# A change to a kernel

A Trainium2 kernel in Tile for eight cores. Each change is traced through the code before it is run; then its result is given, and at the end why.

## The inputs

From the reference program:

~~~python
kernel_name = 'mk_macaron_d1_jaxref_r8_6e2d94'
~~~

The reference program's inputs, by name, type and shape, before any split over the cores:

~~~text
L0_attn_x: bfloat16 [1, 2048, 128]
L0_attn_norm1_w: bfloat16 [128]
L0_attn_norm1_b: bfloat16 [128]
L0_attn_norm2_w: bfloat16 [128]
L0_attn_norm2_b: bfloat16 [128]
L0_attn_wq: bfloat16 [128, 128]
L0_attn_wk: bfloat16 [128, 128]
L0_attn_wv: bfloat16 [128, 128]
L0_attn_wo: bfloat16 [128, 128]
L0_attn_w1: bfloat16 [512, 128]
L0_attn_b1: bfloat16 [512]
L0_attn_w2: bfloat16 [128, 512]
L0_attn_b2: bfloat16 [128]
L0_attn_ls1: bfloat16 [128]
L0_attn_ls2: bfloat16 [128]
L0_ffn_Wr: bfloat16 [128, 8]
L0_ffn_Wu: bfloat16 [7, 128, 512]
L0_ffn_Wg: bfloat16 [7, 128, 512]
L0_ffn_Wd: bfloat16 [7, 512, 128]
L0_ffn_Wu_s: bfloat16 [128, 512]
L0_ffn_Wg_s: bfloat16 [128, 512]
L0_ffn_Wd_s: bfloat16 [512, 128]
~~~

## The kernel

This version passes the check below.

~~~python
import numpy as np
import concourse.bass as bass
import concourse.tile as tile
from concourse import mybir
from concourse.kernels.custom_comms.mesh import tile_mesh_allgather_device
F = mybir.dt.float32
B = mybir.dt.bfloat16
H = mybir.dt.float16
I32 = mybir.dt.int32
ACT = mybir.ActivationFunctionType
OP = mybir.AluOpType
AX = mybir.AxisListType
EPS = 1e-5
WINDOW = 125
CAP = 64
NS = 7 * CAP
RT8 = float(np.sqrt(8.0))
def input_shard_spec():
    return {"L0_attn_x": (None, ("core_a", "core_b", "hbm"), None)}
def _consts():
    import ml_dtypes
    i = np.arange(128)
    ident = np.eye(128)
    ustrict = (i[:, None] < i[None, :]).astype(np.float64)
    rm = np.zeros((128, 128))
    for e in range(128):
        j = e % 8
        if j < 4:
            rm[e + 4, e] = -1.0
        else:
            rm[e - 4, e] = 1.0
    own = ((i[None, :] - i[:, None] >= 0) & (i[None, :] - i[:, None] < WINDOW)).astype(np.float64)
    prev = ((i[None, :] + 128 - i[:, None]) < WINDOW).astype(np.float64)
    hd = i // 8
    before = (hd // 4) * 4 + (hd % 4 + 3) % 4
    bdrot = (hd[:, None] == before[None, :]).astype(np.float64)
    c1 = np.concatenate([ident, ustrict], 1).astype(ml_dtypes.bfloat16)
    c2 = np.concatenate([rm, own, prev, bdrot], 1).astype(ml_dtypes.bfloat16)
    qm = ((i[:, None] % 32) // 8 == np.arange(4)[None, :]).astype(np.float64)
    even = (qm[:, 0] + qm[:, 2])[:, None]
    c0, n0 = 75.0 * RT8 / 8.0, -1.02 / 8.0
    odd = 1.0 - even
    cf = np.concatenate([i[:, None], qm, even, odd, c0 * even, c0 * odd, n0 * even, n0 * odd, 0 * even + 1e-12], 1).astype(np.float32)
    inv = 1.0 / 10000.0 ** (np.arange(0, 8, 2) / 8.0)
    tab = np.zeros((8, 128, 642), np.float64)
    tabh = np.zeros((8, 128, 256), np.float64)
    for c in range(8):
        t = np.arange(256) + c * 256
        f = t[None, :] * inv[i % 4][:, None]
        fh = (t[None, 0:128] - 128) * inv[i % 4][:, None]
        tabh[c] = np.concatenate([np.cos(fh), np.sin(fh)], 1)
        tab[c, :, 0:256] = np.cos(f)
        tab[c, :, 256:512] = np.sin(f)
        tab[c, :, 512:640] = prev * (1.0 if c > 0 else 0.0)
        tab[c, :, 640:642] = 1.0 if c > 0 else 0.0
    return c1, c2, cf, tab.astype(np.float16), tabh.astype(np.float16)
class K:
    pass
def rsqrt(k, out, v, eps):
    k.nc.vector.tensor_scalar(out, v, eps, None, OP.add)
    k.nc.gpsimd.tensor_tensor(out, out, k.mhalf[:, 0:out.shape[1]], OP.pow)
def early_stats(k, src):
    nc = k.nc
    nc.vector.bn_stats(k.st[:, 1, :], src)
    nc.vector.bn_aggr(k.mv[:, 1, :], k.st[:, 1, :])
    rsqrt(k, k.r[:, 1:2], k.mv[:, 1, 1:2], EPS)
class Warm:
    def __init__(self, k):
        self.k, self.t = k, k.pp.tile([128, 512], F, name="warm", tag="a")
    def __call__(self, n):
        for _ in range(n):
            self.k.nc.tensor.matmul(self.t[:, 0:128], lhsT=self.k.ones[:], rhs=self.k.ones[:], start=True, stop=True)
class Acc:
    def __init__(self, nc):
        self.nc, self.start = nc, True
    def __call__(self, out, lhsT, rhs, stop=False):
        self.nc.tensor.matmul(out, lhsT=lhsT, rhs=rhs, start=self.start, stop=stop, skip_group_check=True)
        self.start = False
def moe(k, src, last, hooks, warm):
    nc, tc, wp, pp, dp = k.nc, k.tc, k.wp, k.pp, k.dp
    sfx = "_m2" if last else "_m1"
    def hook(n):
        if n in hooks:
            hooks[n]()
    st, mv, r = k.st, k.mv, k.r
    z = dp.tile([128, 2, 128], B, name="z" + sfx)
    m = dp.tile([128, 2], F, name="m" + sfx)
    mb = m[:].unsqueeze(2).broadcast_to([128, 2, 8])
    oh = dp.tile([128, 2, 8], B, name="oh" + sfx)
    def stats(b):
        nc.vector.bn_stats(st[:, b, :], src[:, b, :])
        nc.vector.bn_aggr(mv[:, b, :], st[:, b, :])
    def onehot():
        nc.vector.reduce_max(m[:], L[:], axis=AX.X)
        nc.vector.tensor_tensor(oh[:], L[:], mb, OP.is_ge)
    def zn(b):
        nc.vector.tensor_scalar(z[:, b, :], k.x2p[b] if last else src[:, b, :], mv[:, b, 0:1], r[:, b:b + 1], OP.subtract, OP.mult)
    def zt(b):
        nc.tensor.transpose(zp[:, b * 128:(b + 1) * 128], z[:, b, :], k.ident)
    zp = pp.tile([128, 256], B, name="zp", tag="b")
    R = pp.tile([128, 2, 8], F, name="R", tag="b")
    nc.tensor.matmul(R[:], lhsT=k.ones[0:1, :], rhs=k.base[0:1, 0:2, :], start=True, stop=False)
    if last:
        L = k.L
        onehot()
        zn(1)
        nc.vector.bn_stats(st[:, 0, :], k.x2p[0])
    else:
        tp = pp.tile([128, 256], B, name="tpb", tag="b")
        xT = dp.tile([128, 256], B, name="xTb")
        for b in range(2):
            nc.tensor.transpose(tp[:, b * 128:(b + 1) * 128], src[:, b, :], k.ident)
        warm(4)
        stats(0)
        stats(1)
        rsqrt(k, r[:], mv[:, :, 1], EPS)
        hook("router")
        nc.vector.tensor_copy(xT[:], tp[:])
        L = pp.tile([128, 2, 8], F, name="L", tag="b")
        for b in range(2):
            nc.tensor.matmul(L[:, b, :], lhsT=xT[:, b * 128:(b + 1) * 128], rhs=k.Wr_hi[:], start=True, stop=False)
            nc.tensor.matmul(L[:, b, :], lhsT=xT[:, b * 128:(b + 1) * 128], rhs=k.Wr_lo[:], start=False, stop=True)
        warm(3)
        onehot()
    nc.tensor.matmul(R[:], lhsT=k.ustrict, rhs=oh[:], start=False, stop=False)
    nc.tensor.matmul(R[:, 1, :], lhsT=k.ones[:], rhs=oh[:, 0, :], start=False, stop=True)
    warm(11 if last else 3)
    sl = dp.tile([128, 2, 8], F, name="sl" + sfx)
    slot = dp.tile([128, 2], F, name="slot" + sfx)
    ta = dp.tile([128, 2, 8], F, name="ta" + sfx)
    tb = dp.tile([128, 2, 8], F, name="tb" + sfx)
    P = dp.tile([128, 2, NS], B, name="P" + sfx)
    slot_h = dp.tile([128, 2], H, name="sloth" + sfx)
    zT = dp.tile([128, 256], B, name="zT" + sfx)
    srow = pp.tile([128, 256], F, name="srow", tag="b")
    xg = [pp.tile([128, w], F, name="xg", tag="b") for w in (4 * CAP, 3 * CAP)]
    xs = dp.tile([128, NS], B, name="xs" + sfx)
    def pm(lo, hi):
        for b in range(2):
            nc.vector.tensor_scalar(P[:, b, lo:hi], k.iota_h[:, lo:hi], slot[:, b:b + 1], None, OP.is_equal)
    def gather(i):
        lo, hi = ((0, 4 * CAP), (4 * CAP, NS))[i]
        for b in range(2):
            nc.tensor.matmul(xg[i][:], lhsT=z[:, b, :], rhs=P[:, b, lo:hi], start=(b == 0), stop=(b == 1))
    if last:
        nc.vector.tensor_tensor(sl[:], oh[:], R[:], OP.mult)
        nc.vector.bn_aggr(mv[:, 0, :], st[:, 0, :])
        nc.vector.tensor_reduce(slot[:], sl[:], axis=AX.X, op=OP.add)
        rsqrt(k, r[:, 0:1], mv[:, 0, 1:2], EPS)
        nc.vector.tensor_tensor(ta[:], mb, L[:], OP.subtract)
        zt(1)
        warm(4)
        pm(0, 4 * CAP)
        zn(0)
        zt(0)
    else:
        zn(0)
        zt(0)
        nc.vector.tensor_tensor(sl[:], oh[:], R[:], OP.mult)
        zn(1)
        zt(1)
        warm(4)
        nc.vector.tensor_reduce(slot[:], sl[:], axis=AX.X, op=OP.add)
        nc.vector.tensor_tensor(ta[:], mb, L[:], OP.subtract)
        pm(0, 4 * CAP)
    nc.scalar.copy(zT[:], zp[:])
    gather(0)
    pm(4 * CAP, NS)
    gather(1)
    nc.vector.tensor_copy(slot_h[:], slot[:])
    nc.gpsimd.tensor_tensor(ta[:], ta[:], r[:].unsqueeze(2).broadcast_to([128, 2, 8]), OP.mult)
    nc.scalar.copy(xs[:, 0:4 * CAP], xg[0][:])
    if last:
        for b in range(2):
            nc.scalar.copy(src[:, b, :], k.x2p[b])
    nc.scalar.activation(tb[:], ta[:], ACT.Tanh, scale=0.5)
    nc.vector.tensor_copy(xs[:, 4 * CAP:], xg[1][:])
    hs = dp.tile([128, 4, 256], B, name="hs" + sfx)
    tiles = {}
    def shA(cc):
        ag, au = tiles["s", cc] = [pp.tile([128, 512], F, name="a", tag="a") for _ in range(2)]
        for a, W in ((ag, k.Wg_s), (au, k.Wu_s)):
            for c in range(2):
                nc.tensor.matmul(a[:, c * 256:(c + 1) * 256], lhsT=W[:, 2 * cc + c::4], rhs=zT[:], start=True, stop=True)
    def shS(cc):
        ag, au = tiles["s", cc]
        s = dp.tile([128, 512], B, name="s" + sfx, tag="s", bufs=3)
        nc.scalar.activation(s[:], ag[:], ACT.Silu)
        nc.vector.scalar_tensor_tensor(hs[:, 2 * cc:2 * cc + 2, :].rearrange("p c t -> p (c t)"), s[:], 0.5, au[:], OP.mult, OP.mult)
    shA(0)
    nc.gpsimd.tensor_scalar(ta[:], tb[:], 1.0, None, OP.add)
    nc.gpsimd.tensor_scalar(tb[:], tb[:], -1.0, 1.0, OP.mult, OP.add)
    nc.vector.reciprocal(ta[:], ta[:])
    nc.gpsimd.tensor_tensor(ta[:], ta[:], tb[:], OP.mult)
    shS(0)
    shA(1)
    for b in range(2):
        nc.tensor.matmul(srow[:, b * 128:(b + 1) * 128], lhsT=slot_h[:, b:b + 1].broadcast_to([128, 128]), rhs=k.ident, start=True, stop=True)
    p = dp.tile([128, 2], F, name="p" + sfx)
    nc.vector.tensor_reduce(p[:], ta[:], axis=AX.X, op=OP.add)
    ph = dp.tile([128, 2], H, name="ph" + sfx)
    with nc.allow_low_precision(reason="weight of a bf16 operand"):
        nc.vector.reciprocal(ph[:], p[:])
    shS(1)
    srow_h = dp.tile([128, 256], H, name="srowh" + sfx)
    nc.scalar.copy(srow_h[:], srow[:])
    PT = dp.tile([128, 4, 256], B, name="PT" + sfx)
    tok = (lambda b: slice(b, None, 2)) if last else (lambda b: slice(b * 128, (b + 1) * 128))
    y = dp.tile([128, 4, 128], B, name="y" + sfx)
    ps = dp.tile([128, 4], F, name="psl" + sfx)
    pq = pp.tile([128, 4], F, name="pq", tag="b")
    yps = [pp.tile([128, 2, 128], F, name="yp", tag="b") for _ in range(2)]
    acc = pp.tile([128, 2, 128], F, name="acc", tag="b")
    add = Acc(nc)
    hts = {}
    NE = (2, 2, 2, 1)
    if last:
        k.oh2 = oh
    else:
        k.oh1 = oh
    def eA(g):
        ag, au = tiles["e", g] = [pp.tile([128, 512], F, name="a", tag="a") for _ in range(2)]
        for a, W in ((ag, k.Wg), (au, k.Wu)):
            for i in range(NE[g]):
                e = 2 * g + i
                for c in range(4):
                    o = (i * 4 + c) * CAP
                    nc.tensor.matmul(a[:, o:o + CAP], lhsT=W[:, e, c::4], rhs=xs[:, e * CAP:(e + 1) * CAP], start=True, stop=True)
    def eS(g):
        (ag, au), w = tiles["e", g], NE[g] * CAP
        s = dp.tile([128, 512], B, name="s" + sfx, tag="s", bufs=3)
        nc.scalar.activation(s[:, 0:4 * w], ag[:, 0:4 * w], ACT.Silu)
        h = hts[g] = dp.tile([128, 512], B, name="h" + sfx, tag="h", bufs=3)
        nc.vector.tensor_tensor(h[:, 0:4 * w], s[:, 0:4 * w], au[:, 0:4 * w], OP.mult)
    def eD(g):
        for i in range(NE[g]):
            for c in range(4):
                o = (i * 4 + c) * CAP
                nc.tensor.matmul(yps[g % 2][i * CAP:(i + 1) * CAP, g // 2, :], lhsT=hts[g][:, o:o + CAP], rhs=k.Wd[:, 2 * g + i, c, :], start=(c == 0), stop=(c == 3))
    def eY(g):
        w = NE[g] * CAP
        nc.scalar.activation(y[0:w, g, :], yps[g % 2][0:w, g // 2, :], ACT.Copy, scale=ps[0:w, g:g + 1])
    def eC(g):
        w = NE[g] * CAP
        for b in range(2):
            add(acc[:, b, :], PT[0:w, g, tok(b)], y[0:w, g, :], stop=(g == 3))
    def ePT(g):
        w = NE[g] * CAP
        eng = nc.gpsimd if g else nc.vector
        eng.tensor_scalar(PT[0:w, g, :], srow_h[0:w, :], float(g * 128), k.iota_p[0:w, 0:1], OP.subtract, OP.is_equal)
    eA(0)
    for gg in range(4):
        for b in range(2):
            ww = min(128, NS - 128 * gg)
            nc.tensor.matmul(pq[0:ww, gg:gg + 1], lhsT=P[:, b, gg * 128:gg * 128 + ww], rhs=ph[:, b:b + 1], start=(b == 0), stop=(b == 1))
    eA(1)
    eS(0)
    nc.vector.tensor_copy(ps[:, 0:3], pq[:, 0:3])
    nc.vector.tensor_copy(ps[0:64, 3:4], pq[0:64, 3:4])
    for g in range(4):
        ePT(g)
    def shD(b):
        for c in range(4):
            add(acc[:, b, :], hs[:, c, tok(b)], k.Wd_s[:, c, :])
    shD(0)
    eS(1)
    eA(2)
    eD(0)
    eS(2)
    eY(0)
    shD(1)
    eA(3)
    eD(1)
    eS(3)
    if last:
        for b in range(2):
            for q in range(2):
                add(acc[64 * q:64 * q + 64, b, :], k.ident_f[:, b::2], src[:, q, :])
    else:
        add(acc[:], k.ident, src[:])
        hook("prep")
    eC(0)
    eY(1)
    eD(2)
    eY(2)
    eC(1)
    eD(3)
    eY(3)
    eC(2)
    if last:
        flags(k)
    eC(3)
    return acc
def flags(k):
    nc, dp = k.nc, k.dp
    cnt = k.pp.tile([128, 48], F, name="cnt", tag="b")
    nc.tensor.matmul(cnt[:], lhsT=k.ones[0:1, :], rhs=k.lim[:], start=True, stop=False)
    for i, oh in enumerate((k.oh1, k.oh2)):
        for b in range(2):
            nc.tensor.matmul(cnt[:, 8 * i:8 * i + 8], lhsT=k.ones[:], rhs=oh[:, b, :], start=False, stop=False)
    nc.tensor.matmul(cnt[:, 16:48], lhsT=k.ones[:], rhs=k.bad, start=False, stop=True)
    fl = dp.tile([128, 2], F, name="fl")
    flb = dp.tile([128, 2], B, name="flb")
    nc.vector.tensor_reduce(fl[:, 0:1], cnt[:, 0:16], axis=AX.X, op=OP.add)
    nc.vector.reduce_max(fl[:, 1:2], cnt[:], axis=AX.X)
    nc.vector.tensor_scalar(flb[:], fl[:, 0:1].broadcast_to([128, 2]), float(512 - 2 * (7 * CAP + 4096)), fl[:, 1:2], OP.subtract, OP.max)
    tile_mesh_allgather_device(k.tc, k.flx[:], flb[:], "R p f -> S p R f", replica_groups=[list(range(8))])
def attention(k, x1, hooks):
    nc, tc, wp, pp, dp = k.nc, k.tc, k.wp, k.pp, k.dp
    warm = Warm(k)
    st = dp.tile([128, 2, 6], F, name="sta")
    mv = dp.tile([128, 2, 2], F, name="mva")
    for b in range(2):
        nc.vector.bn_stats(st[:, b, :], x1[:, b, :])
    for b in range(2):
        nc.vector.bn_aggr(mv[:, b, :], st[:, b, :])
    r1 = dp.tile([128, 2], F, name="r1")
    r12 = dp.tile([128, 2], F, name="r12")
    rsqrt(k, r12[:], mv[:, :, 1], EPS * EPS / (1.0 + EPS))
    rsqrt(k, r1[:], mv[:, :, 1], EPS)
    x1s = dp.tile([128, 2, 128], F, name="x1s")
    nc.vector.tensor_copy(x1s[:], x1[:])
    hooks["weights"]()
    hooks["ffn_w1"]()
    warm(2)
    zh = dp.tile([128, 2, 128], B, name="zh")
    zhp = pp.tile([128, 256], B, name="zhp", tag="b")
    hT = dp.tile([128, 256], B, name="hT")
    for b in range(2):
        nc.vector.tensor_scalar(zh[:, b, :], x1[:, b, :], mv[:, b, 0:1], r12[:, b:b + 1], OP.subtract, OP.mult)
        nc.tensor.transpose(zhp[:, b * 128:(b + 1) * 128], zh[:, b, :], k.ident)
    hooks["ffn_w2"]()
    nc.vector.tensor_scalar(hT[:], zhp[:], k.vec[:, 0:1], k.vec[:, 1:2], OP.mult, OP.add)
    zr = dp.tile([128, 2, 128], F, name="zr")
    raw = pp.tile([128, 2, 256], F, name="raw", tag="b")
    rot = pp.tile([128, 2, 256], F, name="rot", tag="b")
    for t, i in ((rot, 1), (raw, 0)):
        nc.tensor.matmul(t[:, 0, :], lhsT=k.wkT[:, i * 128:i * 128 + 128], rhs=hT[:], start=True, stop=True)
        nc.tensor.matmul(t[:, 1, :], lhsT=k.wqT[:, i * 128:i * 128 + 128], rhs=hT[:], start=True, stop=True)
    vp = pp.tile([128, 2, 128], F, name="vp", tag="b")
    for b in range(2):
        nc.tensor.matmul(vp[:, b, :], lhsT=hT[:, b * 128:(b + 1) * 128], rhs=k.wvT[:], start=True, stop=True)
    hx = k.hx
    sq = dp.tile([128, 2, 256], B, name="sq")
    trot = dp.tile([128, 2, 256], B, name="trot")
    traw = dp.tile([128, 2, 256], B, name="traw")
    kqr = dp.tile([128, 2, 256], B, name="kqr")
    kr, qr = kqr[:, 0, :], kqr[:, 1, :]
    kmx = dp.tile([128, 2], F, name="kmx")
    kq = dp.tile([128, 2], F, name="kq")
    cos = k.tab[:, 0:256].unsqueeze(1).broadcast_to([128, 2, 256])
    sin = k.tab[:, 256:512].unsqueeze(1).broadcast_to([128, 2, 256])
    nc.vector.tensor_tensor(trot[:], rot[:], sin, OP.mult)
    nc.scalar.activation(sq[:], raw[:], ACT.Square)
    nc.vector.tensor_copy(k.hflag[:], k.tab[:, 640:641])
    nc.gpsimd.tensor_scalar(k.qmaskh[:], k.qmask, k.hflag[:, 0:1], None, OP.mult)
    knqn = pp.tile([128, 2, 2, 128], F, name="knqn", tag="b")
    kn, qn = knqn[:, 0], knqn[:, 1]
    nc.tensor.matmul(knqn[:], lhsT=k.bdrot, rhs=sq[:], start=True, stop=True)
    nc.scalar.copy(hx[:, 128:256], vp[:, 1, :])
    warm(8)
    nc.vector.tensor_tensor(traw[:], raw[:], cos, OP.mult)
    nc.vector.reduce_max(kmx[:], kn, axis=AX.X)
    nc.vector.tensor_tensor(qr, traw[:, 1, :], trot[:, 1, :], OP.add)
    nc.vector.tensor_tensor(kq[:, 1:2], kmx[:, 0:1], kmx[:, 1:2], OP.max)
    nc.vector.tensor_tensor(kr, traw[:, 0, :], trot[:, 0, :], OP.add)
    km = dp.tile([128, 4, 3, 128], B, name="km")
    va = dp.tile([128, 3, 16, 9], B, name="va")
    nc.gpsimd.memset(va[:, :, :, 8:9], 1.0)
    qm = dp.tile([128, 2, 2, 128], B, name="qm")
    bnd = dp.tile([128, 2, 128], F, name="bnd")
    def shift_a(qb):
        nc.scalar.activation(bnd[:, qb, :], qn[:, qb, :], ACT.Ln, scale=kq[:, qb:qb + 1], bias=k.tiny[:, 0:1])
        nc.scalar.activation(bnd[:, qb, :], bnd[:, qb, :], ACT.Exp, scale=0.5)
    def shift_b(qb, q, eng):
        eng.tensor_scalar(qm[:, qb, q, :], qr[:, qb * 128:qb * 128 + 128], (k.meven, k.modd)[q], (k.codd, k.ceven)[q], OP.mult, OP.add)
    def shift_c(qb):
        for q, mk in ((0, k.nodd), (1, k.neven)):
            nc.vector.scalar_tensor_tensor(qm[:, qb, q, :], bnd[:, qb, :], mk, qm[:, qb, q, :], OP.mult, OP.add)
    kr2 = kr.rearrange("p (b t) -> p b t", b=2)
    def qmk(j):
        j = j % 4
        return k.qmask[:, j:j + 1]
    shift_a(1)
    shift_b(1, 0, nc.gpsimd)
    shift_b(1, 1, nc.vector)
    nc.vector.tensor_scalar(km[:, 0, 1:3, :], kr2, qmk(0), qmk(1), OP.mult, OP.add)
    nc.scalar.activation(km[:, 2, 1:3, :], kr2, ACT.Identity, bias=qmk(3), scale=qmk(2))
    nc.vector.tensor_scalar(km[:, 1, 1:3, :], kr2, qmk(1), qmk(2), OP.mult, OP.add)
    nc.scalar.activation(km[:, 3, 1:3, :], kr2, ACT.Identity, bias=qmk(0), scale=qmk(3))
    shift_c(1)
    nc.gpsimd.tensor_copy(hx[:, 256:257], kmx[:, 1:2])
    nc.gpsimd.tensor_copy(hx[:, 0:128], kr[:, 128:256])
    nc.vector.tensor_copy(va[:, 1:3, :, 0:8], vp[:].rearrange("p b (h d) -> p b h d", d=8))
    with tc.collective(replica_groups=[list(range(8))], shared_outs=[k.every[:]], sems=1) as cc:
        (recv,) = cc.sems
        cc.remote_dma_broadcast_einops(k.every[:], hx[:], remote_sem=recv, repeat="R p f -> S p R f")
        for q in range(2):
            shift_b(0, q, nc.gpsimd)
        cc.wait_inc(recv, 16, acquire=[k.every[:]])
    halo = lambda a, b: k.every[:, bass.ds(k.hslot, 1), a:b].rearrange("p a f -> p (a f)")
    nc.gpsimd.tensor_scalar(kq[:, 0:1], halo(256, 257), k.hflag[:, 0:1], kmx[:, 0:1], OP.mult, OP.max)
    for j in range(4):
        nc.gpsimd.tensor_scalar(km[:, j, 0, :], halo(0, 128), k.qmaskh[:, j:j + 1], qmk(j + 1), OP.mult, OP.add)
    nc.gpsimd.tensor_copy(va[:, 0, :, 0:8], halo(128, 256).rearrange("p (h d) -> p h d", d=8))
    for b in (1, 0):
        nc.gpsimd.tensor_scalar(zr[:, b, :], x1s[:, b, :], mv[:, b, 0:1], r1[:, b:b + 1], OP.subtract, OP.mult)
    xb = dp.tile([128, 2, 128], F, name="xb")
    h2T = dp.tile([128, 2, 128], B, name="h2T")
    chunks = [(qb, kb, g) for qb, kb in ((1, 1), (1, 2), (0, 1), (0, 0)) for g in range(4)]
    sc, Pt, ops, opa = {}, {}, {}, {}
    def cS(c):
        for i in range(2):
            sc[c + i] = pp.tile([128, 512], F, name="s", tag="a")
        for j in range(4):
            for i in range(2):
                qb, kb, g = chunks[c + i]
                nc.tensor.matmul(sc[c + i][:, j * 128:(j + 1) * 128], lhsT=km[32 * g:32 * g + 32, j, kb, :],
                                 rhs=qm[32 * g:32 * g + 32, qb, j % 2, :], start=True, stop=True)
    def cE(c):
        P = Pt[c] = dp.tile([128, 4, 128], B, name="Pa", tag="Pa", bufs=8)
        nc.scalar.activation(P[:].rearrange("p h q -> p (h q)"), sc[c][:], ACT.Exp, scale=1.0 / RT8)
    def cM(c):
        qb, kb, g = chunks[c]
        mask = k.own if kb == qb + 1 else (k.tab[:, 512:640] if qb == 0 else k.prev)
        nc.vector.tensor_tensor(Pt[c][:], Pt[c][:], mask.unsqueeze(1).broadcast_to([128, 4, 128]), OP.mult)
    def cV(c):
        qb, kb, g = chunks[c]
        if qb not in ops:
            ops[qb] = pp.tile([128, 16, 9], F, name="op", tag="b")
            opa[qb] = Acc(nc)
        for h in range(4):
            opa[qb](ops[qb][:, g * 4 + h, :], Pt[c][:, h, :], va[:, kb, g * 4 + h, :], stop=(c % 8 >= 4))
    rd = dp.tile([128, 2, 16], F, name="rd")
    bad = dp.tile([128, 2, 16], B, name="bad")
    k.bad = bad[:].rearrange("p a b -> p (a b)")
    o = dp.tile([128, 2, 128], B, name="o")
    oT = dp.tile([128, 2, 128], B, name="oT")
    st2 = dp.tile([128, 2, 6], F, name="st2")
    mv2 = dp.tile([128, 2, 2], F, name="mv2")
    rb = dp.tile([128, 2], F, name="rb")
    zb = dp.tile([128, 2, 128], B, name="zb")
    fps, fos = {}, {}
    xbT = dp.tile([128, 2, 128], F, name="xbT")
    def t1(qb):
        op = ops[qb]
        nc.vector.reciprocal(rd[:, qb, :], op[:, :, 8])
        nc.gpsimd.tensor_scalar(bad[:, qb, :], rd[:, qb, :], 1e30, None, OP.is_gt)
        nc.vector.tensor_tensor(o[:, qb, :].rearrange("p (h d) -> p h d", d=8), op[:, :, 0:8], rd[:, qb, :].unsqueeze(2).broadcast_to([128, 16, 8]), OP.mult)
    aos = {}
    def t2a(qb):
        ao = aos[qb] = pp.tile([128, 128], F, name="ao", tag="b")
        nc.tensor.matmul(ao[:], lhsT=k.ident_f[:], rhs=zr[:, qb, :], start=True, stop=False)
    def t2p(qb):
        oTp = pp.tile([128, 128], B, name="oTp", tag="b")
        nc.tensor.transpose(oTp[:], o[:, qb, :], k.ident)
        return oTp
    def t2(qb, oTp):
        nc.vector.tensor_copy(oT[:, qb, :], oTp[:])
        nc.tensor.matmul(aos[qb][:], lhsT=oT[:, qb, :], rhs=k.woT[:], start=False, stop=True)
    def t3(qb):
        ao = aos[qb]
        nc.vector.bn_stats(st2[:, qb, :], ao[:])
        nc.vector.bn_aggr(mv2[:, qb, :], st2[:, qb, :])
        rsqrt(k, rb[:, qb:qb + 1], mv2[:, qb, 1:2], EPS)
        nc.vector.tensor_tensor(xb[:, qb, :], x1s[:, qb, :], ao[:], OP.add)
    def t4(qb):
        nc.vector.tensor_scalar(zb[:, qb, :], aos[qb][:], mv2[:, qb, 0:1], rb[:, qb:qb + 1], OP.subtract, OP.mult)
        zbp = pp.tile([128, 128], B, name="zbp", tag="b")
        nc.tensor.transpose(zbp[:], zb[:, qb, :], k.ident)
        return zbp
    def t4b(qb):
        fp = fps[qb] = pp.tile([128, 4, 128], F, name="fp", tag="a")
        fadd = fps[qb, 0] = Acc(nc)
        for c in range(4):
            fadd(fp[:, c, :], k.b1row[0:1, c::4], k.ones[0:1, :])
    def t5(qb, zbp):
        nc.vector.tensor_scalar(h2T[:, qb, :], zbp[:], k.vec[:, 2:3], k.vec[:, 3:4], OP.mult, OP.add)
        for c in range(4):
            fps[qb, 0](fps[qb][:, c, :], k.w1T[:, c, :], h2T[:, qb, :], stop=True)
    def t6a(qb):
        xbp = pp.tile([128, 128], F, name="xbp", tag="b")
        nc.tensor.transpose(xbp[:], xb[:, qb, :], k.ident_f[:])
        return xbp
    def t6b(qb, xbp):
        nc.vector.tensor_copy(xbT[:, qb, :], xbp[:])
    def t6(qb):
        t6b(qb, t6a(qb))
    cS(0)
    cS(2)
    def step(c):
        if c == 3:
            hooks["router2"]()
            for b in (1, 0):
                nc.gpsimd.tensor_tensor(x1s[:, b, :], x1s[:, b, :], k.b2bc[:], OP.add)
        elif c == 9:
            t1(1)
            t2a(1)
        elif c == 12:
            t2(1, t2p(1))
        elif c == 14:
            t2a(0)
    for c in range(16):
        cE(c)
        if c == 3:
            nc.scalar.activation(bnd[:, 0, :], qn[:, 0, :], ACT.Ln, scale=kq[:, 0:1], bias=k.tiny[:, 0:1])
        if c == 4:
            nc.scalar.activation(bnd[:, 0, :], bnd[:, 0, :], ACT.Exp, scale=0.5)
        if c == 15:
            nc.scalar.preload_act_table(ACT.Gelu)
        if c == 5:
            shift_c(0)
        cM(c)
        if c > 1:
            cV(c - 2)
        if c % 2 == 1 and c + 3 < 16:
            cS(c + 3)
        step(c)
    cV(14)
    cV(15)
    t3(1)
    t4b(1)
    t1(0)
    oTp = t2p(0)
    zbp = t4(1)
    t2(0, oTp)
    xbp = t6a(1)
    t5(1, zbp)
    fT = dp.tile([128, 2, 4, 128], B, name="fT")
    nc.scalar.activation(fT[:, 1], fps[1][:], ACT.Gelu)
    warm = Warm(k)
    t3(0)
    t6b(1, xbp)
    t4b(0)
    warm(4)
    x2 = dp.tile([128, 2, 128], F, name="x2")
    k.L = pp.tile([128, 2, 8], F, name="L2", tag="b")
    def f0(qb):
        fo = fos[qb] = pp.tile([128, 128], F, name="fo", tag="b")
        nc.tensor.matmul(fo[:], lhsT=k.ident_f[:], rhs=xb[:, qb, :], start=True, stop=False)
        nc.tensor.matmul(k.L[:, qb, :], lhsT=xbT[:, qb, :], rhs=k.Wr_c[:], start=True, stop=False)
    def f1(qb):
        fo = fos[qb]
        for c in range(4):
            nc.tensor.matmul(k.L[:, qb, :], lhsT=fT[:, qb, c, :], rhs=k.w2r[:, c, :], start=False, stop=(c == 3))
        for c in range(4):
            nc.tensor.matmul(fo[:], lhsT=fT[:, qb, c, :], rhs=k.w2T[:, c, :], start=False, stop=(c == 3))
    f0(1)
    zbp = t4(0)
    xbp = t6a(0)
    f1(1)
    t5(0, zbp)
    t6b(0, xbp)
    f0(0)
    warm(1)
    nc.scalar.activation(fT[:, 0], fps[0][:], ACT.Gelu)
    nc.scalar.preload_act_table(ACT.Silu)
    k.x2p = [fos[0][:], fos[1][:]]
    k.pre()
    f1(0)
    return x2, warm
def dense_moe(k, src, nb, dst):
    nc, pp, dp = k.nc, k.pp, k.dp
    def tile(shape, dt, name):
        return dp.tile(shape, dt, name="dm_" + name, tag="dm_" + name, bufs=1)
    for b in range(nb):
        x = src[:, b, :]
        st, mv, r = tile([128, 6], F, "st"), tile([128, 2], F, "mv"), tile([128, 1], F, "r")
        nc.vector.bn_stats(st[:], x)
        nc.vector.bn_aggr(mv[:], st[:])
        rsqrt(k, r[:], mv[:, 1:2], EPS)
        tp = pp.tile([128, 128], F, name="dm_tp", tag="b")
        nc.tensor.transpose(tp[:], x, k.ident_f[:])
        xT = tile([128, 128], F, "xT")
        nc.vector.tensor_copy(xT[:], tp[:])
        L = pp.tile([128, 8], F, name="dm_L", tag="b")
        nc.tensor.matmul(L[:], lhsT=xT[:], rhs=k.Wr_c[:], start=True, stop=True)
        m, oh, ta, tb, p = tile([128, 1], F, "m"), tile([128, 8], F, "oh"), tile([128, 8], F, "ta"), tile([128, 8], F, "tb"), tile([128, 1], F, "p")
        nc.vector.reduce_max(m[:], L[:], axis=AX.X)
        nc.vector.tensor_tensor(oh[:], L[:], m[:].broadcast_to([128, 8]), OP.is_ge)
        nc.vector.tensor_tensor(oh[:], oh[:], k.first[:], OP.mult)
        nc.vector.reduce_max(p[:], oh[:], axis=AX.X)
        nc.vector.tensor_tensor(oh[:], k.first[:], p[:].broadcast_to([128, 8]), OP.is_equal)
        nc.vector.tensor_tensor(ta[:], m[:].broadcast_to([128, 8]), L[:], OP.subtract)
        nc.vector.tensor_scalar(ta[:], ta[:], r[:, 0:1], None, OP.mult)
        nc.scalar.activation(tb[:], ta[:], ACT.Tanh, scale=0.5)
        nc.vector.tensor_scalar(ta[:], tb[:], 1.0, None, OP.add)
        nc.vector.reciprocal(ta[:], ta[:])
        nc.vector.tensor_scalar(tb[:], tb[:], -1.0, 1.0, OP.mult, OP.add)
        nc.vector.tensor_tensor(ta[:], ta[:], tb[:], OP.mult)
        nc.vector.tensor_reduce(p[:], ta[:], axis=AX.X, op=OP.add)
        nc.vector.reciprocal(p[:], p[:])
        nc.vector.tensor_scalar(oh[:], oh[:], p[:, 0:1], None, OP.mult)
        z = tile([128, 128], B, "z")
        nc.vector.tensor_scalar(z[:], x, mv[:, 0:1], r[:, 0:1], OP.subtract, OP.mult)
        zp = pp.tile([128, 128], B, name="dm_zp", tag="b")
        nc.tensor.transpose(zp[:], z[:], k.ident)
        zT = tile([128, 128], B, "zT")
        nc.vector.tensor_copy(zT[:], zp[:])
        nc.vector.tensor_copy(dst[:, b, :], x)
        for e in range(8):
            up, gp = (pp.tile([128, 512], F, name="dm_a", tag="a") for _ in range(2))
            for t, W in ((gp, k.Wg_s[:] if e == 7 else k.Wg[:, e, :]), (up, k.Wu_s[:] if e == 7 else k.Wu[:, e, :])):
                for c in range(4):
                    nc.tensor.matmul(t[:, c * 128:(c + 1) * 128], lhsT=W[:, c::4], rhs=zT[:], start=True, stop=True)
            s, h = tile([128, 512], B, "s"), tile([128, 512], B, "h")
            nc.scalar.activation(s[:], gp[:], ACT.Silu)
            nc.vector.tensor_tensor(h[:], s[:], up[:], OP.mult)
            yp = pp.tile([128, 128], F, name="dm_y", tag="b")
            for c in range(4):
                nc.tensor.matmul(yp[:], lhsT=h[:, c * 128:(c + 1) * 128], rhs=k.Wd_s[:, c, :] if e == 7 else k.Wd[:, e, c, :], start=(c == 0), stop=(c == 3))
            nc.vector.scalar_tensor_tensor(dst[:, b, :], yp[:], 0.5 if e == 7 else oh[:, e:e + 1], dst[:, b, :], OP.mult, OP.add)
def slow_path(k, xt, xo):
    nc, pp, dp = k.nc, k.pp, k.dp
    def tile(shape, dt, name, bufs=1):
        return dp.tile(shape, dt, name="sl_" + name, tag="sl_" + name, bufs=bufs)
    xf = tile([128, 3, 128], F, "xf")
    x1 = tile([128, 3, 128], F, "x1")
    tile_mesh_allgather_device(k.tc, k.every_x[:], xt[:, 1, :], "R p f -> S p R f", replica_groups=[list(range(8))])
    nc.gpsimd.tensor_copy(xf[:, 0, :], k.every_x[:, bass.ds(k.hslot, 1), :].rearrange("p a f -> p (a f)"))
    nc.vector.tensor_copy(xf[:, 1:3, :], xt[:])
    dense_moe(k, xf, 3, x1)
    st, mv, r1, r12 = tile([128, 3, 6], F, "st"), tile([128, 3, 2], F, "mv"), tile([128, 3], F, "r1"), tile([128, 3], F, "r12")
    hp = pp.tile([128, 384], B, name="sl_hp", tag="b")
    zh, hT = tile([128, 128], B, "zh", 2), tile([128, 384], B, "hT")
    for b in range(3):
        nc.vector.bn_stats(st[:, b, :], x1[:, b, :])
        nc.vector.bn_aggr(mv[:, b, :], st[:, b, :])
        rsqrt(k, r12[:, b:b + 1], mv[:, b, 1:2], EPS * EPS / (1.0 + EPS))
        rsqrt(k, r1[:, b:b + 1], mv[:, b, 1:2], EPS)
        nc.vector.tensor_scalar(zh[:], x1[:, b, :], mv[:, b, 0:1], r12[:, b:b + 1], OP.subtract, OP.mult)
        nc.tensor.transpose(hp[:, b * 128:(b + 1) * 128], zh[:], k.ident)
    nc.vector.tensor_scalar(hT[:], hp[:], k.vec[:, 0:1], k.vec[:, 1:2], OP.mult, OP.add)
    rope = tile([128, 2, 384], B, "rope")
    t0, t1 = tile([128, 384], F, "t0"), tile([128, 384], F, "t1")
    for q, w in ((0, k.wkT), (1, k.wqT)):
        for i, t in ((0, t0), (1, t1)):
            ps = pp.tile([128, 384], F, name="sl_p", tag="b")
            nc.tensor.matmul(ps[:], lhsT=w[:, i * 128:i * 128 + 128], rhs=hT[:], start=True, stop=True)
            nc.vector.tensor_tensor(t[:, 0:128], ps[:, 0:128], k.tabh[:, i * 128:i * 128 + 128], OP.mult)
            nc.vector.tensor_tensor(t[:, 128:384], ps[:, 128:384], k.tab[:, i * 256:i * 256 + 256], OP.mult)
        nc.vector.tensor_tensor(rope[:, q, :], t0[:], t1[:], OP.add)
    vp = pp.tile([128, 3, 128], F, name="sl_v", tag="b")
    for b in range(3):
        nc.tensor.matmul(vp[:, b, :], lhsT=hT[:, b * 128:(b + 1) * 128], rhs=k.wvT[:], start=True, stop=True)
    v = tile([128, 3, 128], B, "v")
    nc.vector.tensor_copy(v[:], vp[:])
    qj = tile([128, 4, 256], B, "qj")
    for j in range(4):
        nc.vector.tensor_scalar(qj[:, j, :], rope[:, 1, 128:384], k.qmask[:, j:j + 1], None, OP.mult)
    add = tile([128, 2, 256], F, "add")
    pm = tile([128, 128], B, "pm")
    nc.vector.tensor_copy(pm[:], k.tab[:, 512:640])
    for qb in range(2):
        mp = pp.tile([128, 256], B, name="sl_m", tag="b")
        nc.tensor.transpose(mp[:, 0:128], pm[:] if qb == 0 else k.prev, k.ident)
        nc.tensor.transpose(mp[:, 128:256], k.own, k.ident)
        nc.vector.tensor_scalar(add[:, qb, :], mp[:], -1.0, 1e30, OP.add, OP.mult)
    x2 = tile([128, 2, 128], F, "x2")
    for qb in range(2):
        o = tile([128, 128], B, "o")
        for h in range(16):
            g, j = h // 4, h % 4
            s = pp.tile([128, 256], F, name="sl_s", tag="a")
            nc.tensor.matmul(s[:], lhsT=qj[32 * g:32 * g + 32, j, qb * 128:qb * 128 + 128], rhs=rope[32 * g:32 * g + 32, 0, qb * 128:qb * 128 + 256], start=True, stop=True)
            sm, mx, den, P = tile([128, 256], F, "sm"), tile([128, 1], F, "mx"), tile([128, 1], F, "den"), tile([128, 256], B, "P")
            nc.vector.tensor_tensor(sm[:], s[:], add[:, qb, :], OP.add)
            nc.vector.reduce_max(mx[:], sm[:], axis=AX.X)
            nc.vector.tensor_scalar(mx[:], mx[:], -1.0 / RT8, None, OP.mult)
            nc.scalar.activation(P[:], sm[:], ACT.Exp, scale=1.0 / RT8, bias=mx[:, 0:1], accum_out=den[:, 0:1])
            nc.vector.reciprocal(den[:], den[:])
            tp = pp.tile([128, 256], B, name="sl_t", tag="b")
            PT = tile([128, 256], B, "PT")
            for i in range(2):
                nc.tensor.transpose(tp[:, i * 128:i * 128 + 128], P[:, i * 128:i * 128 + 128], k.ident)
            nc.vector.tensor_copy(PT[:], tp[:])
            op = pp.tile([128, 8], F, name="sl_o", tag="b")
            for i in range(2):
                nc.tensor.matmul(op[:], lhsT=PT[:, i * 128:i * 128 + 128], rhs=v[:, qb + i, h * 8:h * 8 + 8], start=(i == 0), stop=(i == 1))
            nc.vector.tensor_scalar(o[:, h * 8:h * 8 + 8], op[:], den[:, 0:1], None, OP.mult)
        tp = pp.tile([128, 128], B, name="sl_t2", tag="b")
        nc.tensor.transpose(tp[:], o[:], k.ident)
        oT = tile([128, 128], B, "oT")
        nc.vector.tensor_copy(oT[:], tp[:])
        ao = pp.tile([128, 128], F, name="sl_ao", tag="b")
        nc.tensor.matmul(ao[:], lhsT=oT[:], rhs=k.woT[:], start=True, stop=True)
        b1, zb, h2 = tile([128, 128], F, "b1"), tile([128, 128], B, "zb"), tile([128, 128], B, "h2")
        st2, mv2, rb = tile([128, 6], F, "st2"), tile([128, 2], F, "mv2"), tile([128, 1], F, "rb")
        nc.vector.tensor_scalar(b1[:], x1[:, qb + 1, :], mv[:, qb + 1, 0:1], r1[:, qb + 1:qb + 2], OP.subtract, OP.mult)
        nc.vector.tensor_tensor(b1[:], b1[:], ao[:], OP.add)
        nc.vector.bn_stats(st2[:], b1[:])
        nc.vector.bn_aggr(mv2[:], st2[:])
        rsqrt(k, rb[:], mv2[:, 1:2], EPS)
        nc.vector.tensor_scalar(zb[:], b1[:], mv2[:, 0:1], rb[:, 0:1], OP.subtract, OP.mult)
        nc.tensor.transpose(tp[:], zb[:], k.ident)
        nc.vector.tensor_scalar(h2[:], tp[:], k.vec[:, 2:3], k.vec[:, 3:4], OP.mult, OP.add)
        fp = pp.tile([128, 4, 128], F, name="sl_fp", tag="b")
        fT = tile([128, 4, 128], B, "fT")
        for c in range(4):
            nc.tensor.matmul(fp[:, c, :], lhsT=k.w1T[:, c, :], rhs=h2[:], start=True, stop=False)
            nc.tensor.matmul(fp[:, c, :], lhsT=k.b1row[0:1, c::4], rhs=k.ones[0:1, :], start=False, stop=True)
        nc.scalar.activation(fT[:], fp[:], ACT.Gelu)
        fo = pp.tile([128, 128], F, name="sl_fo", tag="b")
        for c in range(4):
            nc.tensor.matmul(fo[:], lhsT=fT[:, c, :], rhs=k.w2T[:, c, :], start=(c == 0), stop=False)
        nc.tensor.matmul(fo[:], lhsT=k.ones[0:1, :], rhs=k.b2s[0:1, :], start=False, stop=True)
        nc.vector.tensor_tensor(b1[:], b1[:], x1[:, qb + 1, :], OP.add)
        nc.vector.tensor_tensor(x2[:, qb, :], b1[:], fo[:], OP.add)
    x3 = tile([128, 2, 128], F, "x3")
    dense_moe(k, x2, 2, x3)
    for b in range(2):
        for q in range(2):
            yp = pp.tile([64, 128], F, name="sl_y", tag="b")
            nc.tensor.matmul(yp[:], lhsT=k.ident_f[:, b::2], rhs=x3[:, q, :], start=True, stop=True)
            nc.vector.tensor_copy(xo[64 * q:64 * q + 64, b, :], yp[:])
def kernel(tc, ins, outs):
    nc = tc.nc
    out = outs[0]
    k = K()
    k.nc, k.tc = nc, tc
    i_ = {n.replace("L0_attn_", "").replace("L0_ffn_", ""): v[:] for n, v in ins.items()}
    c1, c2, cf, tab, tabh = _consts()
    c1_d = nc.inline_tensor(c1, name="cst_1")
    c2_d = nc.inline_tensor(c2, name="cst_2")
    cf_d = nc.inline_tensor(cf, name="cst_f")
    tab_d = nc.inline_tensor(tab, name="cst_tab")
    tabh_d = nc.inline_tensor(tabh, name="cst_tabh")
    with tc.sbuf_pool(name="w", bufs=1) as wp, tc.sbuf_pool(name="d", bufs=1) as dp, tc.psum_pool(name="ps", bufs=1) as pp0, \
            tc.manual_schedule(engines={nc.tensor.engine, nc.vector.engine, nc.scalar.engine, nc.gpsimd.engine}):
        k.wp, k.dp = wp, dp
        class PP:
            def tile(self, shape, dt, name, tag):
                return pp0.tile(shape, dt, name=name, tag=tag, bufs=4)
        k.pp = pp = PP()
        xt = wp.tile([128, 2, 128], B, name="xt")
        nc.sync.dma_start(out=xt[:], in_=i_["x"][0].rearrange("(b p) d -> p b d", p=128))
        c1t = wp.tile([128, 256], B, name="c1t")
        nc.scalar.dma_start(out=c1t[:], in_=c1_d[:])
        k.ident, k.ustrict = c1t[:, 0:128], c1t[:, 128:256]
        Wr = wp.tile([128, 8], B, name="Wr")
        nc.gpsimd.dma_start(out=Wr[:], in_=i_["Wr"])
        k.Wu_s = wp.tile([128, 512], B, name="Wu_s")
        k.Wg_s = wp.tile([128, 512], B, name="Wg_s")
        k.Wd_s = wp.tile([128, 4, 128], B, name="Wd_s")
        nc.scalar.dma_start(out=k.Wg_s[:], in_=i_["Wg_s"])
        nc.sync.dma_start(out=k.Wu_s[:], in_=i_["Wu_s"])
        nc.scalar.preload_act_table(ACT.Silu)
        cft = wp.tile([128, 12], F, name="cft")
        nc.gpsimd.dma_start(out=cft[:], in_=cf_d[:])
        k.iota_p, k.qmask, k.meven, k.modd = cft[:, 0:1], cft[:, 1:5], cft[:, 5:6], cft[:, 6:7]
        k.ceven, k.codd, k.neven, k.nodd, k.tiny = (cft[:, 7 + j:8 + j] for j in range(5))
        vrow = wp.tile([6, 128], B, name="vrow")
        k.b1row = wp.tile([1, 512], B, name="b1row")
        br = wp.tile([1, 2, 128], B, name="br")
        k.Wu = wp.tile([128, 7, 512], B, name="Wu")
        k.Wg = wp.tile([128, 7, 512], B, name="Wg")
        k.Wd = wp.tile([128, 7, 4, 128], B, name="Wd")
        k.tab = wp.tile([128, 642], H, name="tab")
        c2t = wp.tile([128, 512], B, name="c2t")
        k.rm2, k.own, k.prev, k.bdrot = c2t[:, 0:128], c2t[:, 128:256], c2t[:, 256:384], c2t[:, 384:512]
        wsm = {n: wp.tile([128, 128], B, name=n + "_sb") for n in ("wk", "wq", "wv", "wo")}
        w1s = wp.tile([128, 4, 128], B, name="w1s")
        w2s = wp.tile([128, 512], B, name="w2s")
        def load_up(lo, hi):
            nc.sync.dma_start(out=k.Wg[:, lo:hi, :], in_=i_["Wg"][lo:hi].rearrange("e p f -> p e f"))
            small()
            nc.sync.dma_start(out=k.Wu[:, lo:hi, :], in_=i_["Wu"][lo:hi].rearrange("e p f -> p e f"))
            small()
        def load_down(lo, hi):
            nc.sync.dma_start(out=k.Wd[:, lo:hi, :, :], in_=i_["Wd"][lo:hi].rearrange("e (p c) d -> p e c d", c=4))
            small()
        def load_experts(lo, hi):
            load_up(lo, hi)
            load_down(lo, hi)
        smalls = [(vrow[j:j + 1, :], n) for j, n in enumerate(["norm1_w", "norm1_b", "norm2_w", "norm2_b", "ls1", "ls2"])]
        smalls += [(k.b1row[:], "b1"), (br[:, 0, :], "b2"), (br[:, 1, :], "ls2")]
        def small():
            if smalls:
                dst, n = smalls.pop(0)
                nc.sync.dma_start(out=dst, in_=i_[n].unsqueeze(0))
        load_experts(0, 2)
        nc.sync.dma_start(out=k.Wd_s[:], in_=i_["Wd_s"].rearrange("(p c) d -> p c d", c=4))
        load_experts(2, 4)
        pid = nc.sync.partition_id()
        load_up(4, 6)
        load_up(6, 7)
        load_down(4, 6)
        load_down(6, 7)
        nc.sync.dma_start(out=c2t[:], in_=c2_d[:])
        for n in ("wk", "wq", "wv"):
            nc.sync.dma_start(out=wsm[n][:], in_=i_[n])
        nc.sync.dma_start(out=w1s[:], in_=i_["w1"].rearrange("(p c) d -> p c d", c=4))
        nc.sync.dma_start(out=w2s[:], in_=i_["w2"])
        nc.sync.dma_start(out=wsm["wo"][:], in_=i_["wo"])
        nc.sync.dma_start(out=k.tab[:], in_=tab_d[bass.ds(pid, 1), :, :].rearrange("a p f -> (a p) f"))
        k.tabh = wp.tile([128, 256], H, name="tabh")
        nc.sync.dma_start(out=k.tabh[:], in_=tabh_d[bass.ds(pid, 1), :, :].rearrange("a p f -> (a p) f"))
        gpid = nc.gpsimd.partition_id()
        k.hslot = nc.gpsimd.snap((gpid + 7) % 8)
        k.ones = wp.tile([128, 128], B, name="ones")
        nc.vector.memset(k.ones[:], 1.0)
        k.first = wp.tile([128, 8], F, name="first")
        for e in range(8):
            nc.vector.memset(k.first[:, e:e + 1], float(8 - e))
        k.mhalf = wp.tile([128, 2], F, name="mhalf")
        nc.vector.memset(k.mhalf[:], -0.5)
        mcol = wp.tile([128, 128], B, name="mcol")
        nc.vector.memset(mcol[:], 1.0 / 128.0)
        k.base = wp.tile([1, 2, 8], B, name="base")
        for e in range(8):
            nc.vector.memset(k.base[:, :, e:e + 1], float(CAP * e) if e < 7 else 16384.0)
        k.iota_h = wp.tile([128, NS], H, name="iota_h")
        nc.gpsimd.iota(k.iota_h[:], pattern=[[1, NS]], base=0, channel_multiplier=0, allow_small_or_imprecise_dtypes=True)
        warm = Warm(k)
        warm(18)
        wm = pp.tile([128, 8], F, name="wm", tag="b")
        nc.tensor.matmul(wm[:], lhsT=mcol[:], rhs=Wr[:], start=True, stop=True)
        k.Wr_c = wp.tile([128, 8], F, name="Wr_c")
        k.Wr_hi = wp.tile([128, 8], B, name="Wr_hi")
        k.Wr_lo = wp.tile([128, 8], B, name="Wr_lo")
        k.ident_f = wp.tile([128, 128], F, name="ident_f")
        k.vec = wp.tile([128, 6], F, name="vec")
        k.wkT = wp.tile([128, 256], B, name="wkT")
        k.wqT = wp.tile([128, 256], B, name="wqT")
        k.wvT = wp.tile([128, 128], B, name="wvT")
        k.woT = wp.tile([128, 128], B, name="woT")
        k.w1T = wp.tile([128, 4, 128], B, name="w1T")
        k.w2T = wp.tile([128, 4, 128], B, name="w2T")
        k.w2r = wp.tile([128, 4, 8], B, name="w2r")
        k.b2s = wp.tile([1, 128], B, name="b2s")
        k.hx = wp.tile([128, 258], B, name="hx")
        k.every = wp.tile([128, 8, 258], B, name="every_h")
        k.qmaskh = wp.tile([128, 4], F, name="qmaskh")
        k.every_x = wp.tile([128, 8, 128], B, name="every_x")
        k.hflag = wp.tile([128, 1], F, name="hflag")
        k.b2bc = wp.tile([128, 128], F, name="b2bc")
        w2x = wp.tile([128, 512], B, name="w2x")
        wos = wp.tile([128, 128], B, name="wos")
        def router():
            nc.vector.tensor_tensor(k.Wr_c[:], Wr[:], wm[:], OP.subtract)
            nc.vector.tensor_copy(k.Wr_hi[:], k.Wr_c[:])
            nc.vector.tensor_tensor(k.Wr_lo[:], k.Wr_c[:], k.Wr_hi[:], OP.subtract)
        def prep():
            vp_ = pp.tile([128, 6], B, name="vecp", tag="b")
            nc.tensor.transpose(vp_[:], vrow[:], k.ident[0:6, 0:6])
            nc.vector.tensor_copy(k.vec[:], vp_[:])
            nc.vector.tensor_scalar(k.vec[:, 0:1], k.vec[:, 0:1], float((1.0 + EPS) ** -0.5), None, OP.mult)
            nc.gpsimd.tensor_copy(k.ident_f[:], k.ident)
            nc.gpsimd.memset(k.hx[:, 256:258], 0.0)
            nc.gpsimd.tensor_tensor(k.b2s[:], br[:, 0, :], br[:, 1, :], OP.mult)
        def weights():
            for n, dst in (("wk", k.wkT), ("wq", k.wqT)):
                t = pp.tile([128, 256], F, name="wtp", tag="b")
                nc.tensor.matmul(t[:, 0:128], lhsT=wsm[n][:], rhs=k.ident, start=True, stop=True)
                nc.tensor.matmul(t[:, 128:256], lhsT=wsm[n][:], rhs=k.rm2, start=True, stop=True)
                nc.scalar.copy(dst[:], t[:])
            t = pp.tile([128, 128], B, name="wtp2", tag="b")
            nc.tensor.transpose(t[:], wsm["wv"][:], k.ident)
            nc.scalar.copy(k.wvT[:], t[:])
            nc.scalar.preload_act_table_set("natural_log_exp_and_others")
            nc.vector.tensor_scalar(w2x[:], w2s[:], k.vec[:, 5:6], None, OP.mult)
            nc.vector.tensor_scalar(wos[:], wsm["wo"][:], k.vec[:, 4:5], None, OP.mult)
        def ffn_w1():
            t = pp.tile([128, 4, 128], B, name="wtp3", tag="b")
            for c in range(4):
                nc.tensor.transpose(t[:, c, :], w1s[:, c, :], k.ident)
            nc.scalar.copy(k.w1T[:], t[:])
        def ffn_w2():
            t = pp.tile([128, 5, 128], B, name="wtp4", tag="b")
            for c in range(4):
                nc.tensor.transpose(t[:, c, :], w2x[:, c::4], k.ident)
            nc.tensor.transpose(t[:, 4, :], wos[:], k.ident)
            nc.scalar.copy(k.w2T[:], t[:, 0:4, :])
            nc.scalar.copy(k.woT[:], t[:, 4, :])
        def router2():
            t = pp.tile([128, 4, 8], F, name="w2rp", tag="b")
            for c in range(4):
                nc.tensor.matmul(t[:, c, :], lhsT=w2x[:, c::4], rhs=k.Wr_hi[:], start=True, stop=False)
                nc.tensor.matmul(t[:, c, :], lhsT=w2x[:, c::4], rhs=k.Wr_lo[:], start=False, stop=True)
            nc.vector.tensor_copy(k.w2r[:], t[:])
            b2p = pp.tile([128, 128], F, name="b2p", tag="b")
            nc.tensor.matmul(b2p[:], lhsT=k.ones[0:1, :], rhs=k.b2s[:], start=True, stop=True)
            nc.vector.tensor_copy(k.b2bc[:], b2p[:])
        def ln_tiles(sfx):
            k.st = dp.tile([128, 2, 6], F, name="st" + sfx)
            k.mv = dp.tile([128, 2, 2], F, name="mv" + sfx)
            k.r = dp.tile([128, 2], F, name="r" + sfx)
        def pre():
            ln_tiles("_m2")
            early_stats(k, k.x2p[1])
        k.pre = pre
        ln_tiles("_m1")
        k.lim = wp.tile([1, 48], B, name="lim")
        nc.gpsimd.memset(k.lim[:], 0.0)
        nc.gpsimd.memset(k.lim[:, 0:16], float(-CAP))
        nc.gpsimd.memset(k.lim[:, 7:16:8], -4096.0)
        k.flx = wp.tile([128, 8, 2], B, name="flx")
        k.xo = wp.tile([128, 256], B, name="xob")
        x1 = moe(k, xt, False, {"router": router, "prep": prep}, warm)
        x2, warm = attention(k, x1, {"weights": weights, "ffn_w1": ffn_w1, "ffn_w2": ffn_w2, "router2": router2})
        acc = moe(k, x2, True, {}, warm)
        fm = wp.tile([1, 1], F, name="fm")
        fi = wp.tile([1, 1], I32, name="fi")
        nc.vector.reduce_max(fm[:], k.flx[0:1], axis=AX.XY)
        nc.vector.tensor_scalar(fi[:], fm[:], 0.5, None, OP.is_gt)
        xo = k.xo
        nc.vector.tensor_copy(xo[:].rearrange("p (b d) -> p b d", b=2), acc[:])
        every = wp.tile([128, 8, 256], B, name="every")
        def exchange():
            tile_mesh_allgather_device(tc, every[:], xo[:], "R p f -> S p R f", replica_groups=[list(range(8))])
            nc.sync.dma_start(out=out[0].rearrange("(r p b) d -> p r (b d)", p=128, b=2), in_=every[:])
        exchange()
        reg = nc.values_load(fi[0:1, 0:1], min_val=0, max_val=1)
        with tc.If(reg > 0):
            slow_path(k, xt, xo[:].rearrange("p (b d) -> p b d", b=2))
            exchange()
~~~

## The check

Each version is built for the chip and then run in the instruction-level simulator with its race detector on. The run must end, and the outputs must be finite and agree with the reference within bounds. A version can fail by a data race, a semaphore race, a deadlock, NaN or inf, wrong values, a read of memory that it has not written, or a refusal by the build. The simulator fills memory that was never written with NaN and refuses most reads of bytes that still belong to an earlier tile. Tile gives a tile its slot at its first write; tiles of one tag take their slots in the order in which the code first writes them, while other ready work may be reordered; a deadlock over slots is found when the kernel is built. The race detector takes semaphore waits and drains, with what follows from them, as order. Queue order serves between TensorE's matmuls and transposes, except in the row-tile case below; on another engine it does not order a compute instruction's write after an earlier compute instruction's read, whatever the distance. It also counts as data races, when nothing orders them, two engines on one PSUM bank and 32-partition quadrant, reads included; two matmuls from different row tiles of one tiling mode into one bank and quadrant; and two Pool instructions in which different Q7 cores both read or both write the same 16 partitions, the cores being counted from each operand's start partition. A wait on an engine's compute instruction covers its earlier compute instructions. Most reads of SBUF or PSUM bytes last written under another tensor's name are refused, padding included.

## Change 1, to the kernel above

~~~diff
--- before.py
+++ after.py
@@ -248,7 +248,16 @@
         w = NE[g] * CAP
         eng = nc.gpsimd if g else nc.vector
         eng.tensor_scalar(PT[0:w, g, :], srow_h[0:w, :], float(g * 128), k.iota_p[0:w, 0:1], OP.subtract, OP.is_equal)
+    def srcadd(b):
+        if last:
+            for q in range(2):
+                add.start = b == 0
+                add(acc[64 * q:64 * q + 64, b, :], k.ident_f[:, b::2], src[:, q, :])
+        else:
+            add(acc[:, b, :], k.ident, src[:, b, :])
     eA(0)
+    srcadd(0)
+    hook("prep")
     for gg in range(4):
         for b in range(2):
             ww = min(128, NS - 128 * gg)
@@ -268,27 +277,21 @@
     eD(0)
     eS(2)
     eY(0)
+    srcadd(1)
     shD(1)
     eA(3)
     eD(1)
     eS(3)
-    if last:
-        for b in range(2):
-            for q in range(2):
-                add(acc[64 * q:64 * q + 64, b, :], k.ident_f[:, b::2], src[:, q, :])
-    else:
-        add(acc[:], k.ident, src[:])
-        hook("prep")
     eC(0)
     eY(1)
     eD(2)
     eY(2)
-    eC(1)
     eD(3)
     eY(3)
-    eC(2)
     if last:
         flags(k)
+    eC(1)
+    eC(2)
     eC(3)
     return acc
 def flags(k):
@@ -901,8 +904,6 @@
         acc = moe(k, x2, True, {}, warm)
         fm = wp.tile([1, 1], F, name="fm")
         fi = wp.tile([1, 1], I32, name="fi")
-        nc.vector.reduce_max(fm[:], k.flx[0:1], axis=AX.XY)
-        nc.vector.tensor_scalar(fi[:], fm[:], 0.5, None, OP.is_gt)
         xo = k.xo
         nc.vector.tensor_copy(xo[:].rearrange("p (b d) -> p b d", b=2), acc[:])
         every = wp.tile([128, 8, 256], B, name="every")
@@ -910,6 +911,8 @@
             tile_mesh_allgather_device(tc, every[:], xo[:], "R p f -> S p R f", replica_groups=[list(range(8))])
             nc.sync.dma_start(out=out[0].rearrange("(r p b) d -> p r (b d)", p=128, b=2), in_=every[:])
         exchange()
+        nc.vector.reduce_max(fm[:], k.flx[0:1], axis=AX.XY)
+        nc.vector.tensor_scalar(fi[:], fm[:], 0.5, None, OP.is_gt)
         reg = nc.values_load(fi[0:1, 0:1], min_val=0, max_val=1)
         with tc.If(reg > 0):
             slow_path(k, xt, xo[:].rearrange("p (b d) -> p b d", b=2))
~~~

### Trace

1. The diff, hunk by hunk.
- Hunk 1 adds `srcadd(b)`. It writes PSUM tile `acc` (tag "b", [128,2,128] F, 1 KiB per partition, one bank) and sets `add.start`. `srcadd(0)` and `hook("prep")` now come right after `eA(0)`, ahead of the `pq` matmuls. `prep` uses a "b" tile `vecp` and writes `k.vec`, `k.ident_f`, `k.hx[:,256:258]` and `k.b2s`.
- Hunk 2 puts `srcadd(1)` before `shD(1)` and removes the old residual block. It moves `eC(1)` and `eC(2)` below `flags(k)`, so `cnt` is written earlier relative to `acc`.
- Hunk 3 removes the reads of `k.flx` from before the `xo` copy.
- Hunk 4 puts those two vector instructions after `exchange()`, before `values_load`.

2. Accumulation start, first `moe` (`last` False). `add = Acc(nc)` has `start=True`. `srcadd(0)` issues `add(acc[:, 0, :], k.ident, src[:, 0, :])`: M=128, start, columns 0..127. The Trainium skill's PSUM page says first_mm clears the bits of the whole 2 KiB bank over the written quadrants, so all four quadrants are clear and columns 0..127 are then set. `shD(0)` adds four products to columns 0..127. `srcadd(1)` comes with start False and finds columns 128..255 clear, so it overwrites. `shD(1)` adds, then `eC(0)` through `eC(3)` add to both halves. Each term appears once: source, four shared chunks, four expert groups. The sum is complete.

3. Second `moe` (`last` True). Does the second start wipe the first? For b=0, q=0: `add.start = b == 0` gives True, output `acc[0:64, 0, :]`, quadrants 0 and 1. For q=1 start is set True again, output `acc[64:128, 0, :]`, quadrants 2 and 3. The PSUM page makes the zero region bank × written quadrants, so the second clear leaves quadrants 0 and 1 alone. After q=1, `Acc.__call__` sets start False, and `shD(0)` adds in all quadrants. For b=1, `add.start` is False both times: columns 128..255 are clear and get overwritten. Had start been True only for q=0, quadrants 2 and 3 would keep stale bits; the line inside the q loop sets it for both. Closed.

4. Row mapping in `last`. `k.ident_f[:, b::2]` is [128,64] fp32, so output row 64q+j receives token 2j+b of block q, which agrees with `tok(b)` = `slice(b, None, 2)` in `shD` and `eC`. Both operands are fp32 and K is 128, so there is one row tile and two column tiles over disjoint partitions. `eC(3)` has K=64, at row start 0, after the K=128 matmuls, and keeps `stop=(g == 3)`; it is still the last writer.

5. Sources read earlier. In the second call `src` is `x2`, written by `nc.scalar.copy(src[:, b, :], k.x2p[b])` for b=0,1, ahead of the Tanh. Those stand in the code before `eA(0)`, so `srcadd(0)`, which reads both blocks, depends on them. `ident_f` was written by `prep` in the first call. In the first call `src` is `xt`, loaded by DMA and already transposed. No unwritten read.

6. `prep` earlier. `vrow` comes from six `small()` DMAs, `br` from two later ones, all on the sync queue with destinations written once; nothing on that queue waits for `prep`. PE may stall at the `vecp` transpose and Pool at `k.b2s` until the loads land, but no wait runs back. The Pool instructions all start at partition 0. `k.hx` columns 256..257 are zeroed long before attention's copy into column 256. Since `hooks` is empty in the second call, `hook("prep")` does nothing there.

7. Slots of tag "b" (4), first call. First writes now run: wm, R, tp, L, zp, xg0, xg1, srow, acc, vecp, pq, yp0, yp1. Can five long tiles meet? `acc` stays. `vecp` ends with `nc.vector.tensor_copy(k.vec[:], vp_[:])`. `pq` ends with the two `ps` copies. yp0 is first written in `eD(0)`, yp1 in `eD(1)`. srow ends with `nc.scalar.copy(srow_h[:], srow[:])`, before `eA(0)` in the code. At `eD(1)` the live set is acc, yp0, yp1, and the vector copies need only earlier PE work. Would a strict rotation put yp1 on acc's slot? Rotation from wm=0 gives acc=0 and yp1=0, which would be a cycle. But the same rotation through attention in the code above puts fo(0) on fo(1)'s slot while fo(1) must live to the scalar copies after fo(0)'s, and that code builds; slots come from the free ones. Closed.

8. Slots, second call. Live at entry: fo1, fo0, L2, R. R ends at `sl`, L2 at `ta`, the two fo tiles at the scalar copies, zp at `zT`, xg0 and xg1 at the `xs` copies. All precede `srcadd(0)` except possibly srow, whose scalar copy precedes it too. Then acc, pq, yp0, yp1; `cnt` takes pq's slot. The maximum is 4.

9. `flags` before `eC(1)`. Its PE matmuls read `k.oh1`, `k.oh2`, `k.bad` and `k.lim`, all written. Its vector instructions need only `cnt`. Could its collective hold Pool while `eC` still needs Pool? The Pool `ePT(1..3)` stand well before it, and `eC(1..3)` need only `PT` and `y`; `eY(3)` is on ACT and already issued. Every core reaches `flags` unconditionally. No cycle.

10. `eC(1)` and `eC(2)` after `eY(3)`. `y[:, g, :]` has a separate region per g, and `PT` likewise, so nothing is overwritten. `eD(3)` writes yp1 column block 1 after `eY(1)` read block 0; Tile orders PE and ACT by bank. The clear in `eD(3)` only touches bits, and group 1 is complete.

11. The `flx` read after `exchange()`. `k.flx` has one writer, the allgather in `flags`; `every` and `xo` are other tiles. `fm` and `fi` are written before `values_load(fi...)`, and Tile supplies those waits. One order does vanish: formerly the vector `xo` copy followed `reduce_max`, hence followed the arrival of `flx`. Now a core may have `xo` ready before its `flx` has arrived. Can the second gather's increments meet the first's wait? That needs a shared semaphore without an ordered wait. The body of `tile_mesh_allgather_device` is left out, so this cannot be decided here; the printed collective in attention takes its own `sems=1`. No fault is shown.

12. `slow_path` overwrites `xo` inside the `If`. The first exchange read it earlier, and `fi` is still computed before the branch. Tile keeps the dependency on `xo` as before.

13. Weighing. The riskiest new access is the pair of start matmuls into one bank in step 3, closed by the quadrant-wise zero region and `add.start = b == 0` inside the q loop. The slot order of step 7 closes through the free pool, and only the unseen gather body leaves doubt. The forecast is that the version passes.

Verdict before the run: it passes the check (chance of passing: 82 in 100).

### Result

The version passed the check.

## Why change 1 passed

A near version read memory that it had not written, or went out of bounds:

~~~text
concourse.bass_interp.WorkerFailure: Worker process crashed during simulation: 1 (exit code 1), 2 (exit code 1), 3 (exit code 1), 4 (exit code 1), 5 (exit code 1), 6 (exit code 1), 7 (exit code 1), 8 (exit code 1)
Worker 1 raised RuntimeError: Attempt to read data for psum tensor acc_1058 (id: 84) accessed memory that's potentially conflicting with
- fo_937 (line 735, id: 71)
(The other workers' errors are in this exception's `raised`, and on stderr.)
~~~

From that version to this one:

~~~diff
--- before.py
+++ after.py
@@ -252,4 +252,5 @@
         if last:
             for q in range(2):
+                add.start = b == 0
                 add(acc[64 * q:64 * q + 64, b, :], k.ident_f[:, b::2], src[:, q, :])
         else:
~~~

In the second `moe` call the residual now opens `acc`. `srcadd(0)` opens it with two half-height matmuls, `acc[0:64, 0, :]` and `acc[64:128, 0, :]`. The Trainium skill's PSUM page gives the deciding rule: a start matmul clears the written-bits of its whole 2 KiB bank, but only in the 32-partition quadrants it writes. Elsewhere a matmul without start adds wherever an earlier matmul left the bit set.

`Acc.__call__` sets `self.start = False` after one matmul, so without a reset the q=1 matmul would not clear quadrants 2 and 3. The line `add.start = b == 0` inside the q loop gives both halves a start. For b=1 it gives neither one, and columns 128 to 255 are overwritten because their bits are clear.

The near version differs only by that line. Its message has `acc_1058` reading memory that conflicts with `fo_937`, and `fo` had filled 128 columns on all 128 partitions of its bank. The line changes the start flag of one matmul only, the q=1 matmul for b=0, so the refused read is that matmul adding onto bytes `fo` left. Before change 1, `shD(0)` opened `acc` with one 128-row start matmul, which cleared all four quadrants.

The first call opens `acc` with 128 rows too. The slots also fit: at most four "b" tiles are live.

On a chip. No chip run of this version is shown, and a pass in the simulator leaves that open.

The trace in hindsight. The forecast was right. Step 3 decided it: it gave the clear per quadrant, followed `add.start` through both q trips, and named the near version's fault, "quadrants 2 and 3 would keep stale bits". The recounted numbers agree: yp1 is twelve first writes after wm, and fo(0) is four after fo(1), so strict rotation would share slots in both places. The pass settles the slot doubts of steps 7 and 8 as far as the build goes. It also settles, for the simulator, step 11's doubt over the two gathers, which rested on the left-out body of `tile_mesh_allgather_device`.

To carry over. When a different matmul becomes the first of an accumulation group, check that start matmuls cover every 32-partition quadrant the group writes, since one start clears only the quadrants of its own output.
